# A change to a kernel

A Trainium2 kernel in raw Bass. Each change is traced through the code before it is run; then its result is given, and at the end why.

## The inputs

The reference program's inputs, by name, type and shape:

~~~text
L0_attn_x: float32 [2, 1024, 128]
L0_attn_Wq: float32 [128, 128]
L0_attn_Wk: float32 [128, 128]
L0_attn_Wv: float32 [128, 128]
L0_attn_Wbeta: float32 [128, 32]
L0_attn_bbeta: float32 [32]
L0_attn_Wo: float32 [128, 128]
L0_attn_bo: float32 [128]
L0_attn_ln_gamma: float32 [128]
L0_attn_ln_beta: float32 [128]
L0_ffn_router_w: float32 [8, 128]
L0_ffn_w1: float32 [8, 128, 512]
L0_ffn_w2: float32 [8, 512, 128]
L0_c: float32 [2, 128]
L0_wmod: float32 [128, 768]
~~~

## The kernel

This version passes the check below. Parts that the changes do not touch are left out, as marked.

~~~python
import numpy as np
import concourse.bass as bass
from concourse import mybir
from contextlib import ExitStack
F32 = mybir.dt.float32
BF16 = mybir.dt.bfloat16
U32 = mybir.dt.uint32
ALU = mybir.AluOpType
ACT = mybir.ActivationFunctionType
AX = mybir.AxisListType
P = 128
B, S, DM = 2, 1024, 128
# ... lines 13 to 16 left out
TOPK = 2
# ... lines 18 to 25 left out
GROUPS = B * GPB
# ... lines 27 to 40 left out
CM = CAP - 1
CT = CM // P
ARENA = 21248
ROWS = 12 * 512
FA = (CT + 1) // 2
CH = 1 + FA * P
NHALF = [(0, CH), (CH, CAP - CH)]
FT = FF // P
UPS = [(f, n) for n in range(2) for f in range(FT)]
UPS_A = FT + 1
def last_at(e):
    return CT - 2 if e < NE - 1 else FA - 1
_widths = [("ident", P), ("gk", NSUB * P), ("own", P), ("cq", P), ("ck", P), ("kbias", NSUB),
# ... lines 54 to 63 left out
def constants():
# ... lines 65 to 68 left out
    c[:, COL["ident"]] = np.eye(P)
# ... lines 70 to 104 left out
        self.sem, self.per, self.ahead = sem, per, per if ahead else 0
    def now(self, step, k=None):
        return step * self.per + (self.ahead + (self.per if k is None else k))
    def before(self, step, k=None):
# ... lines 109 to 117 left out
def program(nc, x_d, wall_d, wo_d, rows_d, rwt_d, w1_d, w2_d, ct_d, wmod_d, const_d, bo_d, out_d):
# ... lines 119 to 129 left out
    with ctx:
        def sb(name, shape, dt=F32):
            return ctx.enter_context(nc.sbuf_tensor(name, shape, dt))
        def sem(name):
            return ctx.enter_context(nc.semaphore(name))
# ... lines 135 to 141 left out
        K = {n: const[:, s] for n, s in COL.items()}
        ident = K["ident"]
# ... lines 144 to 181 left out
        X = sb("X", [P, GROUPS, TG * DM])
# ... lines 183 to 251 left out
        xb = carve(2, CT, RW)
# ... lines 253 to 260 left out
        meta = sb("meta", [P, 2, CT, 2])
        orow = carve(2, CT, DM)
        yb = carve(GROUPS, TG, TOPK, DM)
        ys = carve(GROUPS, TG, DM)
        yo = carve(GROUPS, TG, DM)
        yt = carve(GROUPS, TG, DM)
        row_gate = carve(CT, DM)
        gate_d = carve(DM)
        last_gate = carve(DM)
        row_id = sb("row_id", [P, CT])
        second = sb("second", [P, CT])
# ... lines 272 to 274 left out
        ps = ctx.enter_context(nc.psum_tensor("ps", [P, 8, 512], F32))
        S_ps = ps[:, 0:NHG, 0:P]
        D_ps = ps[:, 0:NHG, P:2 * P]
        T0 = ps[:, 0, :]
        T4 = ps[:, 4, :]
        T5 = ps[:, 5, :]
        T6 = ps[:, 6, :]
        T7 = ps[:, 7, :]
        O_ps = ps[:, 6, 0:H * E1]
        Z_ps = ps[:, 4, 0:TG * HC]
        T7_top = ps[:, 7, 256:512]
        U_ps = ps[:, 7, 0:2 * BPT * PW].rearrange("p (a j w) -> p a j w", a=2, w=PW)
# ... lines 287 to 319 left out
        raw_done = event("raw_done", TG)
        zclamp = event("z_clamp", 1)
        zexp = event("z_exp", 1)
        rate_done = event("rate_done", 1)
        sum_ps = event("block_rates_ps", 1)
        sums_done = event("block_rates", 1)
        expo_ps = event("exponents_ps", 2)
        fk_done = event("fk_done", 1)
        ex_done = event("ex_done", 1, "act")
        fq_done = event("fq_done", 1)
        rope_a = event("rope_products", 4 * TG)
        rot_done = event("rot_done", 2)
        rexp_done = event("rexp_done", 1)
        phi_done = event("phi_done", 1)
        qi_done = event("qi_done", TG)
        ks_done = event("ks_done", TG)
        v1_done = event("v1_done", 1)
        vx_done = event("vx_done", BPT)
        tq = event("q_T_ps", 1)
        tfq = event("fq_T_ps", 1)
        tk = event("k_T_ps", 1)
        tfk = event("fk_T_ps", 1)
        tqi = event("qi_T_ps", 2)
        qx_done = event("qx_done", 1)
        fqx_done = event("fqx_done", 1)
        kT_done = event("kT_done", 1)
        fkT_done = event("fkT_done", 1)
        qiT_done = event("qiT_done", 2)
        scored = event("heads_scored", TG, "pe")
        s_copied = event("s_copied", TG, "act")
        w_done = event("weights_done", TG, "dve")
        u_ps = event("u_ps", TG)
        st_done = event("state_done", 2 * NB, "dve")
        sbd_done = event("state_masked", TG)
        att_ps = event("attention_ps", TG, "pe")
        den_done = event("den_done", TG)
        rden_done = event("rden_done", TG)
        y_done = event("y_done", TG, "dve")
        yT_ps = event("yT_ps", 1)
        yT_done = event("yT_done", 1)
        o_ps = event("wo_ps", 1, "pe")
        z3_done = event("z3_done", TG)
        x2_done = event("x2_done", TG)
        n2_done = event("n2_done", TG)
        n2T = event("n2T_ps", 1)
        h2T_done = event("h2T_done", 1)
        h2_ps = event("h2_rows_ps", 1)
        row_done = event("h2_rows", 2, "act")
        s_gated_h, s_resid = sem("gated_h2"), sem("input_with_gated_h2")
        lg_ps = event("logits_ps", 1)
        mx_done = event("top_done", TG)
        ix_done = event("top_index", TG)
        choice_steps = event("choice_steps", 3)
        count_done = event("group_counted", 2)
        rk_ps = event("rank_ps", 1)
        slot_steps = event("slot_steps", 4, "dve")
        idx_done = event("slot_index", 1)
        dl_done = event("logit_gap", 1)
        de_done = event("gap_exp", 1)
        wrow_done = event("row_weights", 4)
        prow_done = event("row_ids", 1)
        s_scat = sem("dispatched_rows")
        w1_in = [event(f"w1_in{u}", 16) for u in range(2)]
        w2_in = [event(f"w2_in{u}", 16) for u in range(2)]
        xb_in = [event(f"xb_in{u}", 16) for u in range(2)]
        s_lastx, s_lastT, s_lastT_sb = sem("last_in"), sem("last_T"), sem("last_T_sb")
        bT_ps = [event(f"slots_T_ps{u}", 1) for u in range(2)]
        bT_done = [event(f"slots_T{u}", 3, "dve") for u in range(2)]
        meta_done = [event(f"slot_meta{u}", 1) for u in range(2)]
        up_ps = [event(f"up_ps{u}", 2 * FT, "pe") for u in range(2)]
        hid_done = [event(f"hidden{u}", 2 * FT, "act") for u in range(2)]
        r_ps = [event(f"rows_ps{u}", CT, "pe") for u in range(2)]
        last_done = [event(f"last_products{u}", FT, "dve") for u in range(2)]
        r_done = [event(f"rows_done{u}", CT + 1, "dve") for u in range(2)]
        osc = [event(f"rows_out{u}", 16 * CT) for u in range(2)]
        outs_left = [event(f"outs_left{u}", 1, "sp") for u in range(2)]
        s_lastO, s_lastR, s_lastS = sem("last_out_T"), sem("last_out_rows"), sem("last_rows_out")
        s_yb = [sem(f"pairs_in{g}") for g in range(GROUPS)]
        s_yt = [sem(f"tokens_in{g}") for g in range(GROUPS)]
        gates_done = event("row_gates", CT + 2)
# ... lines 400 to 405 stand in the diff
            return Part(g, g, 0, TG, (T6, T7, T4, T7_top, ps[:, 3, :] if g < GROUPS - 2 else T4))
        half_a = Part(GROUPS - 1, GROUPS - 1, 0, TG // 2, (T4, T5, T4, T4, T5))
        half_b = Part(GROUPS - 1, GROUPS, TG // 2, TG, (T6, T7, T6, T6, T7))
        def rope_table(name, g, lo, hi):
            v = K[name].rearrange("p (g t d) -> p g t d", g=GROUPS, t=TG)[:, g, lo:hi, :]
            return v.unsqueeze(2).to_broadcast([P, hi - lo, 2 * H, ROPE_HALF])
        def logit_bank(g):
            return Z_ps if g else T6[:, 0:TG * HC]
        def decay_banks(g):
            return (T4, T5) if g else (ps[:, 1, :], T0)
        def proj_bank(g, t):
            return ps[:, 5 - t % 2 if g else 4 + t % 2, :]
        def row_bank(u, a):
            return ps[:, 6 + (u * CT + a) % 2, :]
        def rows_made(e, a):
            return a + 1 + (a > last_at(e))
        def id_table(name, p):
            return K[name].rearrange("p (g t k) -> p g t k", g=GROUPS, k=TOPK)[:, p.g, p.lo:p.hi]
        block = ctx.enter_context(nc.Block())
        def apart(eng):
            eng.sem_inc(s_apart, 1)
        def start_ahead(eng, who):
            for e in ahead_of[who]:
                eng.sem_inc(e.sem, e.ahead)
        @block.sync
        def _(sp):
            sp.dma_start(X[:, 0].rearrange("p (t c) -> p t c", c=DM), x_v[0]).then_inc(s_x0, 16)
            sp.dma_start(cT[:], ct_d).then_inc(s_c, 16)
            sp.dma_start(vec_row[:], rows_d).then_inc(s_vec, 16)
            sp.dma_start(wmod[:], wmod_d).then_inc(s_wmod, 16)
            sp.dma_start(const[:, 0:P], const_d[:, 0:P]).then_inc(s_ident, 16)
            sp.dma_start(wall[:], wall_d).then_inc(s_wall, 16)
            sp.dma_start(const[:, P:NCONST], const_d[:, P:NCONST]).then_inc(s_const, 16)
            sp.dma_start(wo[:], wo_d).then_inc(s_small, 16)
            sp.dma_start(rwt[:], rwt_d).then_inc(s_small, 16)
            sp.dma_start(bo_col[:], bo_d).then_inc(s_bo, 16)
            sp.dma_start(X[:, 1:].rearrange("p g (t c) -> p (g t) c", c=DM),
                         x_d.rearrange("b (t p) c -> p (b t) c", p=P)[:, TG:, :]).then_inc(s_x, 16)
            start_ahead(sp, "sp")
            sp.wait_ge(s_fillms, 3)
            for n in range(12):
                sp.dma_start(disp_d[512 * n:512 * n + 512, :].rearrange("(p a) c -> p (a c)", a=4),
                              fill[:].rearrange("p a c -> p (a c)")).then_inc(s_filled, 16)
            def clear_pairs(lo, hi):
                for n in range(lo, hi):
                    sp.dma_start(pair_d[1024 * n:1024 * n + 1024, :].rearrange("(p a) c -> p (a c)", a=8), zero[:]).then_inc(s_cleared, 16)
            def first_weights(u):
                sp.dma_start(w1t[:, u, :], w1_v(u)).then_inc(w1_in[u].sem, 16)
                sp.dma_start(w2t[:, u], w2_v(u)).then_inc(w2_in[u].sem, 16)
            sp.wait_ge(att_ps.sem, att_ps.now(0))
            clear_pairs(0, 2)
            sp.wait_ge(att_ps.sem, att_ps.now(1, 1))
            clear_pairs(2, 4)
            sp.wait_ge(h2_ps.sem, h2_ps.now(0))
            clear_pairs(4, 6)
            sp.wait_ge(att_ps.sem, att_ps.now(2, 1))
            first_weights(0)
            sp.wait_ge(att_ps.sem, att_ps.now(3, 1))
            first_weights(1)
            sp.wait_ge(s_scat, 16 * GROUPS * TG * TOPK)
            def slots(e):
                return disp_d[bass.ds(e * CAP, CM), :].rearrange("(p a) c -> p (a c)", a=CT)
            sp.dma_start(xb[:, 0, :, :].rearrange("p a c -> p (a c)"), slots(0)).then_inc(xb_in[0].sem, 16)
            sp.dma_start(lastx[:], disp_d[0:NE * CAP, :].rearrange("(e s) c -> e s c", s=CAP)[:, CM, :]).then_inc(s_lastx, 16)
            sp.dma_start(xb[:, 1, :, :].rearrange("p a c -> p (a c)"), slots(1)).then_inc(xb_in[1].sem, 16)
            def next_slots(u, i):
                sp.wait_ge(bT_ps[u].sem, bT_ps[u].now(i))
                sp.wait_ge(meta_done[u].sem, meta_done[u].now(i))
                sp.dma_start(xb[:, u, :, :].rearrange("p a c -> p (a c)"), slots(i * 2 + (u + 2))).then_inc(xb_in[u].sem, 16)
            def outs_gone(u, i):
                sp.wait_ge(osc[u].sem, osc[u].now(i))
                sp.sem_inc(outs_left[u].sem, 1)
            for i in range(NE // 2 - 1):
                next_slots(0, i)
                sp.wait_ge(up_ps[0].sem, up_ps[0].now(i))
                sp.dma_start(w1t[:, 0, :], w1_v(i * 2 + 2)).then_inc(w1_in[0].sem, 16)
                next_slots(1, i)
                sp.wait_ge(r_ps[0].sem, r_ps[0].now(i))
                sp.dma_start(w2t[:, 0], w2_v(i * 2 + 2)).then_inc(w2_in[0].sem, 16)
                outs_gone(0, i)
# ... lines 486 to 490 left out
            sp.wait_ge(osc[0].sem, osc[0].now(NE // 2 - 1) + 16)
            for g in range(GROUPS):
                sp.dma_start(yb[:, g].rearrange("p t k c -> p (t k c)"), pair_v[g]).then_inc(s_yb[g], 16)
            sp.wait_ge(osc[1].sem, osc[1].now(NE // 2 - 1))
            sp.wait_ge(s_lastS, 16)
            for g in SYNC_OUT:
                sp.dma_start(yt[:, g].rearrange("p t c -> p (t c)"), token_v[g]).then_inc(s_yt[g], 16)
            for g in SYNC_OUT:
                sp.wait_ge(s_yo, g + 1)
                sp.dma_start(out_v[g], yo[:, g]).then_inc(s_out, 16)
            sp.wait_ge(s_out, 16 * GROUPS)
        @block.gpsimd
        def _(pool):
# ... lines 504 to 526 left out
            def residual_bias(g):
                pool.wait_ge(n1_done.sem, n1_done.now(g))
                pool.wait_ge(s_tables, 3)
                x_ = rows_of(X, g)
                g_.tensor_tensor(x_, x_, group_table(attn_b, g), ALU.add).then_inc(xb_done.sem, 1)
# ... lines 532 to 559 left out
            def rows_out(u, i, lo, hi):
                for a in range(lo, hi):
                    pool.wait_ge(r_done[u].sem, r_done[u].now(i, rows_made(2 * i + u, a)))
                    apart(pool)
                    pool.indirect_dma_start(pair_d, bass.IndirectOffsetOnAxis(ap=meta[:, u, a, 0:1].bitcast(U32), axis=0),
                                            orow[:, u, a, :], None, bounds_check=PAIRS + NTOK - 1, oob_is_err=False).then_inc(osc[u].sem, 16)
            pool.wait_ge(s_cleared, 16 * 6)
            for i in range(NE // 2 - 1):
                rows_out(0, i, 0, CT)
                rows_out(1, i, 0, CT)
            rows_out(0, NE // 2 - 1, 0, CT)
            def last_rows_out(n):
# ... lines 572 to 574 left out
                pool.indirect_dma_start(pair_d, bass.IndirectOffsetOnAxis(ap=last_idx[:, n:n + 1], axis=0),
                                        lastR[:, n, :], None, bounds_check=PAIRS + NTOK - 1, oob_is_err=False).then_inc(osc[0].sem if n == 0 else s_lastS, 16)
            last_rows_out(0)
            rows_out(1, NE // 2 - 1, 0, FA)
            last_rows_out(1)
            rows_out(1, NE // 2 - 1, FA, CT)
        @block.scalar
        def _(act):
# ... lines 583 to 601 left out
            def normalised(g):
                act.wait_ge(s_shift, min(g + 1, 3))
                at = bass.ds(g + 1, 1)
                for t in range(TG):
                    a_.activation(n1[:, t, :], rows_of(X, g)[:, t, :], ACT.Identity, bias=shift[:, at, t],
# ... lines 607 to 773 left out
            for i in range(NE // 2):
                for u in range(2):
                    for k, (f, n) in enumerate(UPS):
# ... lines 777 to 781 left out
                        a_.activation(hid[:, u, f, c0:c0 + cn], ps[:, k % 4, 0:cn], ACT.Silu).then_inc(hid_done[u].sem, 1)
            act.wait_ge(osc[1].sem, osc[1].now(NE // 2 - 1))
            act.wait_ge(s_lastS, 16)
            for g in SCALAR_OUT:
                act.dma_start(yt[:, g].rearrange("p t c -> p (t c)"), token_v[g]).then_inc(s_yt[g], 16)
            for g in SCALAR_OUT:
                act.wait_ge(s_yo, g + 1)
                act.dma_start(out_v[g], yo[:, g]).then_inc(s_out, 16)
        @block.vector
        def _(dve):
# ... lines 792 to 803 left out
            def layernorm(src, at, done, first, lo=0, hi=TG, ready=None):
# ... lines 805 to 813 left out
                v_.tensor_scalar(ve[:, at, lo:hi], mv[:, at, lo:hi, 1], LN_EPS, None, ALU.add).then_inc(done, 1)
            def rows_of(v, g):
                return v[:, bass.ds(g, 1), :].rearrange("p g (t c) -> p (g t) c", c=DM)
            def statistics(g):
                dve.wait_ge(s_x if g else s_x0, 16)
                layernorm(rows_of(X, g), g + 1, stats_a.sem, g * (2 * TG + 1))
# ... lines 820 to 837 left out
            def rotated(g):
# ... lines 839 to 841 left out
                v_.scalar_tensor_tensor(rv[:, :, 0, :], flat(m1), 1.0, flat(m2), ALU.add, ALU.subtract).then_inc(rot_done.sem, 1)
                v_.scalar_tensor_tensor(rv[:, :, 1, :], flat(m3), 1.0, flat(m4), ALU.add, ALU.add).then_inc(rot_done.sem, 1)
# ... lines 844 to 865 left out
            def states(g, t, first=False):
                dve.wait_ge(u_ps.sem, u_ps.now(g, t + 1))
                for j in range(BPT):
                    n = BPT * t + j
                    for a in range(2):
# ... lines 871 to 881 left out
                        v_.scalar_tensor_tensor(state[:, (n + 1) % NB, a, :], state[:, n, a, :], dec[:, g % 2, at:at + 1],
                                                U_ps[:, a, j, :], ALU.mult, ALU.add).then_inc(st_done.sem, 1)
# ... lines 884 to 901 left out
            def normed(g, t):
                dve.wait_ge(att_ps.sem, att_ps.now(g, t + 1))
                ov_ = O_ps.rearrange("p (h e) -> p h e", e=E1)
                v_.tensor_scalar(den[:, t, :], ov_[:, :, DH], DEN_EPS, None, ALU.add).then_inc(den_done.sem, 1)
# ... lines 906 to 909 left out
            def own_norm(p):
# ... lines 911 to 917 left out
                for t in p.tiles:
                    dve.wait_ge(z3_done.sem, z3_done.now(p.g, t + 1))
                    x_ = rows_of(X, p.g)[:, t, :]
                    v_.scalar_tensor_tensor(x_, z3[:, t, :], rstd[:, 0, t:t + 1], x_, ALU.mult, ALU.add).then_inc(x2_done.sem, 1)
            def second_statistics(p):
                layernorm(rows_of(X, p.g), 0, stats_b.sem, stats_b.now(p.g, p.stats + 2 * p.n + 1), p.lo, p.hi,
                          ready=lambda t: (x2_done.sem, x2_done.now(p.g, t + 1)))
            def second_norm(p):
                dve.wait_ge(rstd_done.sem, rstd_done.now(p.step, 2))
                for t in p.tiles:
                    v_.tensor_scalar(n2[:, t, :], rows_of(X, p.g)[:, t, :], mv[:, 0, t, 0:1], rstd[:, 0, t:t + 1], ALU.subtract, ALU.mult).then_inc(n2_done.sem, 1)
            def choice(p):
# ... lines 930 to 945 left out
                v_.tensor_tensor(msk[:, at], oh[:, at, 0, :], oh[:, at, 1, :], ALU.add).then_inc(choice_steps.sem, 1)
            def counted(p):
                dve.wait_ge(choice_steps.sem, choice_steps.now(p.step, 3))
                v_.tensor_reduce(group_count[:], msk[:, p.lo:p.hi].rearrange("p t e -> p e t"), AX.X, ALU.add).then_inc(count_done.sem, 1)
                dve.wait_ge(count_done.sem, count_done.now(p.step, 1))
                v_.tensor_tensor(pre[:, p.step + 1, :], pre[:, p.step, :], group_count[:], ALU.add).then_inc(count_done.sem, 1)
            def slot(p):
# ... lines 953 to 957 left out
                v_.tensor_reduce(rk[:, at], rm[:, at], AX.X, ALU.add).then_inc(slot_steps.sem, 1)
                dve.wait_ge(slot_steps.sem, slot_steps.now(p.step, 2))
                v_.tensor_scalar(ov[:, at], rk[:, at], float(CAP), 1e6, ALU.is_ge, ALU.mult).then_inc(slot_steps.sem, 1)
                v_.scalar_tensor_tensor(sl[:, at], ef[:, at], float(CAP), rk[:, at], ALU.mult, ALU.add).then_inc(slot_steps.sem, 1)
                dve.wait_ge(slot_steps.sem, slot_steps.now(p.step, 4))
                v_.tensor_tensor(idx[:, p.g, at], sl[:, at], ov[:, at], ALU.add).then_inc(idx_done.sem, 1)
            def weights(p):
                at = slice(p.lo, p.hi)
                dve.wait_ge(de_done.sem, de_done.now(p.step))
                v_.tensor_scalar(dp[:, at], de[:, at], 1.0, None, ALU.add).then_inc(wrow_done.sem, 1)
# ... lines 968 to 974 left out
                v_.tensor_tensor(row[:, p.g, at, :, DM:DM + 1].bitcast(U32).rearrange("p t k o -> p t (k o)"), shifted[:, at],
                                 id_table("pid", p), ALU.add).then_inc(prow_done.sem, 1)
            def residual(g):
# ... lines 978 to 982 left out
                x_ = rows_of(X, g)
                v_.tensor_tensor(x_, x_, gh[:], ALU.add).then_inc(s_resid, 1)
                dve.wait_ge(s_resid, g + 1)
            def gate_tables():
# ... lines 987 to 993 left out
                for n in range(2):
                    v_.scalar_tensor_tensor(gates[:, :, n, :], gsign[:, :, n, :], -1.0, gabs[:, :, n, :], ALU.add, ALU.mult).then_inc(s_gate, 1)
# ... lines 996 to 1075 left out
            v_.tensor_scalar(c_s[:], c_e[:], 1.0, None, ALU.add).then_inc(s_cs, 1)
# ... lines 1077 to 1085 left out
            v_.tensor_copy(vecs[:], ps[:, 1, 0:ROWV]).then_inc(s_vecs, 1)
            def modulation(n, bank):
                j = 2 * n
                mc = ps[:, bank, 0:2 * B].rearrange("p (j b) -> p j b", b=B)
# ... lines 1090 to 1093 left out
                v_.tensor_scalar(modc[:, j + 1:j + 2, :], modc[:, j + 1:j + 2, :], 1.0, None, ALU.add).then_inc(s_modc_sb, 1)
# ... lines 1095 to 1101 left out
            v_.tensor_copy(ident_b[:], ident).then_inc(s_trib, 1)
# ... lines 1103 to 1111 left out
            v_.tensor_copy(mod_b[:].rearrange("p b n c -> p (b n c)"), ps[:, 2, :]).then_inc(s_gate, 2)
# ... lines 1113 to 1132 left out
                dve.wait_ge(s_lastT, 1)
                v_.tensor_copy(lastT[:, 0:NE], T6[:, 0:NE]).then_inc(s_lastT_sb, 1)
                dve.wait_ge(s_lastT_sb, 2)
            def slots_T(u, i, e):
                dve.wait_ge(bT_ps[u].sem, bT_ps[u].now(i))
                dve.wait_ge(up_ps[u].sem, up_ps[u].before(i))
                v_.tensor_copy(bT[:, u, 1:513], T4).then_inc(bT_done[u].sem, 1)
                v_.tensor_copy(bT[:, u, 513:CAP], T5[:, 0:P]).then_inc(bT_done[u].sem, 1)
                if isinstance(e, int) and e == 0:
                    last_slots()
                v_.tensor_copy(bT[:, u, 0:1], lastT[:, e:e + 1] if isinstance(e, int) else lastT[:, bass.ds(e, 1)]).then_inc(bT_done[u].sem, 1)
            def slot_meta(u, i):
                dve.wait_ge(xb_in[u].sem, xb_in[u].now(i))
                dve.wait_ge(outs_left[u].sem, outs_left[u].before(i))
                v_.tensor_copy(meta[:, u], xb[:, u, :, DM:RW]).then_inc(meta_done[u].sem, 1)
            def last_indices():
                dve.wait_ge(s_lastx, 16)
                v_.tensor_copy(last_id[:], lastx[:, DM:DM + 1].bitcast(U32)).then_inc(s_prep, 1)
                dve.wait_ge(s_prep, 1)
                for n in range(2):
                    v_.tensor_tensor(last_idx[:, n:n + 1], last_id[:], K["skip_last"][0:NE, n:n + 1], ALU.add).then_inc(s_prep, 1)
                v_.tensor_tensor(last_b[:], last_id[:], K["batch_at"][0:NE, :], ALU.is_ge).then_inc(s_prep, 1)
                v_.tensor_tensor(gate_d, gate_b[:, 1, 0, :], gate_b[:, 0, 0, :], ALU.subtract).then_inc(s_prep, 1)
                v_.memset(lastO[:], 0.0).then_inc(s_prep, 1)
                dve.wait_ge(s_prep, 6)
                v_.scalar_tensor_tensor(last_gate[0:NE], gate_d[0:NE], last_b[:], gate_b[0:NE, 0, 0, :], ALU.mult, ALU.add).then_inc(s_prep, 1)
            def row_gates(u, i):
                e = 2 * i + u
                second_batch = PAIRS + NTOK // B if e == NE - 1 else PAIRS // B
                dve.wait_ge(meta_done[u].sem, meta_done[u].now(i))
                v_.tensor_copy(row_id[:], meta[:, u, :, 0].bitcast(U32)).then_inc(gates_done.sem, 1)
                dve.wait_ge(gates_done.sem, gates_done.now(e, 1))
                v_.tensor_scalar(second[:], row_id[:], float(second_batch), None, ALU.is_ge).then_inc(gates_done.sem, 1)
                dve.wait_ge(gates_done.sem, gates_done.now(e, 2))
                for a in range(CT):
                    v_.scalar_tensor_tensor(row_gate[:, a, :], gate_d, second[:, a:a + 1], gate_b[:, 0, 0, :], ALU.mult, ALU.add).then_inc(gates_done.sem, 1)
            def rows(u, i, lo, hi):
                for a in range(lo, hi):
                    dve.wait_ge(gates_done.sem, gates_done.now(2 * i + u, a + 3))
                    dve.wait_ge(r_ps[u].sem, r_ps[u].now(i, a + 1))
                    v_.scalar_tensor_tensor(orow[:, u, a, :], row_bank(u, a)[:, 0:P], meta[:, u, a, 1:2], row_gate[:, a, :],
                                            ALU.mult, ALU.mult).then_inc(r_done[u].sem, 1)
            def last_products(u, i):
                dve.wait_ge(w2_in[u].sem, w2_in[u].now(i))
                dve.wait_ge(hid_done[u].sem, hid_done[u].now(i, 1))
                v_.tensor_scalar(last_p[:, u], w2t[:, u, 0, :], hid[:, u, 0, 0:1], None, ALU.mult).then_inc(last_done[u].sem, 1)
                for f in range(1, FT):
                    dve.wait_ge(last_done[u].sem, last_done[u].now(i, f))
                    dve.wait_ge(hid_done[u].sem, hid_done[u].now(i, f + 1))
                    v_.scalar_tensor_tensor(last_p[:, u], w2t[:, u, f, :], hid[:, u, f, 0:1], last_p[:, u], ALU.mult, ALU.add).then_inc(last_done[u].sem, 1)
            def last_out(u, i):
                at = i * 2 + u
                v_.tensor_copy(lastO[:, at:at + 1] if isinstance(i, int) else lastO[:, bass.ds(at, 1)],
                               row_bank(u, last_at(at))[:, P:P + 1]).then_inc(r_done[u].sem, 1)
            def expert(u, i, after):
                row_gates(u, i)
                last_products(u, i)
                rows(u, i, 0, FA)
                if after:
                    slot_meta(*after[:2])
                    slots_T(*after)
                rows(u, i, FA, CT - 1)
                last_out(u, i)
            slots_T(0, 0, 0)
            slot_meta(0, 0)
            last_indices()
            for i in range(NE // 2 - 1):
                expert(0, i, (1, i, i * 2 + 1))
                rows(0, i, CT - 1, CT)
                expert(1, i, (0, i + 1, i * 2 + 2))
                rows(1, i, CT - 1, CT)
            i = NE // 2 - 1
            expert(0, i, (1, i, NE - 1))
            rows(0, i, CT - 1, CT)
            row_gates(1, i)
            dve.wait_ge(s_prep, 7)
            dve.wait_ge(s_lastO, 1)
            v_.scalar_tensor_tensor(lastR[:, 0, :], T4[0:NE, 0:P], lastx[:, DM + 1:RW], last_gate[0:NE], ALU.mult, ALU.mult).then_inc(s_lastR, 1)
            last_products(1, i)
            rows(1, i, 0, FA)
# ... lines 1213 to 1235 stand in the diff
            start_ahead(pe, "pe")
            pe.wait_ge(s_vec, 16)
            pe.wait_ge(s_ms, 4)
            mm(ps[:, 1, 0:ROWV], ones_row[:], vec_row[:], start=True, stop=True).then_inc(s_vecp, 1)
            pe.wait_ge(s_wmod, 16)
            pe.wait_ge(s_csilu, 1)
            def modulation(bank, js):
                for n, j in js:
                    f = mm(ps[:, bank, n * B:(n + 1) * B], wmod[:, j * DM:(j + 1) * DM], c_silu[:], start=True, stop=True)
                f.then_inc(s_modc, 1)
            modulation(0, ((0, 0), (1, 1)))
            pe.wait_ge(s_ident, 16)
            pe.wait_ge(s_wall, 16)
            def tr(out, in_, **kw):
                return nc.tensor.transpose(out, in_, ident[0:in_.shape[0], 0:in_.shape[0]])
            def keep_streaming(bank, n):
                for _ in range(n):
                    mm(bank.rearrange("p (n c) -> p n c", c=P), ident_b[:], later_b[:].unsqueeze(1).to_broadcast([P, 4, P]), start=True, stop=True)
            def norm_T(g):
                for t in range(TG):
                    pe.wait_ge(n1_done.sem, n1_done.now(g, t + 1))
                    f = tr((T5 if g else T4)[:, t * P:(t + 1) * P], n1[:, t, :])
                f.then_inc(n1T.sem, 1)
            def logit_bias(g):
                mm(logit_bank(g), ones_row[:], bias_row[:], start=True, stop=False, skip_group_check=True)
            def decay_logits(g):
                pe.wait_ge(hT_done.sem, hT_done.now(g))
                for t in range(TG):
                    f = mm(logit_bank(g)[:, t * HC:(t + 1) * HC], hT[:, t * P:(t + 1) * P], wall[:, 3 * DM:WALL], start=False, stop=True,
                           skip_group_check=True)
                f.then_inc(logits.sem, 1)
            def project(g, lo, hi):
                pe.wait_ge(hT_done.sem, hT_done.now(g))
                for t in range(lo, hi):
                    if t >= 2:
                        pe.wait_ge(raw_done.sem, raw_done.now(g, t - 1))
                    elif t and g == 1:
                        pe.wait_ge(zclamp.sem, zclamp.now(g))
                    mm(proj_bank(g, t)[:, 0:3 * DM], hT[:, t * P:(t + 1) * P], wall[:, 0:3 * DM], start=True, stop=True).then_inc(proj.sem, 1)
            def exponents(g):
                if g:
                    pe.wait_ge(raw_done.sem, raw_done.now(g))
                pe.wait_ge(rate_done.sem, rate_done.now(g))
                rv = rate[:].rearrange("p t h -> p (t h)")
                across, within = decay_banks(g)
                mm(across[:, 448:448 + BPT], rv, K["blk"], start=True, stop=True).then_inc(sum_ps.sem, 1)
                for i in range(NSUB):
                    f = mm(within[:, i * TG * HC:(i + 1) * TG * HC], K["gk"][:, i * P:(i + 1) * P], rv, start=True, stop=True)
                f.then_inc(expo_ps.sem, 1)
                pe.wait_ge(sums_done.sem, sums_done.now(g))
                for i, n in enumerate(("own", "cq", "ck")):
                    mm(across[:, i * TG * HC:(i + 1) * TG * HC], K[n], rv, start=True, stop=True)
                mm(across[:, 3 * TG * HC:3 * TG * HC + TG * 2 * BPT], K["spread"], sums[:].rearrange("p a b -> p (a b)"),
                   start=True, stop=True).then_inc(expo_ps.sem, 1)
            def query_T(g):
                pe.wait_ge(phi_done.sem, phi_done.now(g))
                if g:
                    pe.wait_ge(dec_done.sem, dec_done.now(g))
                for t in range(TG):
                    f = tr(T4[:, t * P:(t + 1) * P], phi[:, t, 0:H, :].rearrange("p h d -> p (h d)"))
                f.then_inc(tq.sem, 1)
            def query_factors_T(g):
                pe.wait_ge(fk_done.sem, fk_done.now(g))
                pe.wait_ge(fq_done.sem, fq_done.now(g))
                fqv = fq[:].rearrange("p (t h) i -> p t (h i)", t=TG)
                for t in range(TG):
                    f = tr(T5[:, t * P:(t + 1) * P], fqv[:, t, :])
                f.then_inc(tfq.sem, 1)
            def key_T(g, banks=(T4, T5)):
                if banks[0] is T4:
                    pe.wait_ge(qx_done.sem, qx_done.now(g))
                for t in range(TG):
                    f = tr(banks[0][:, t * P:(t + 1) * P], phi[:, t, H:2 * H, :].rearrange("p h d -> p (h d)"))
                f.then_inc(tk.sem, 1)
                if banks[1] is T5:
                    pe.wait_ge(fqx_done.sem, fqx_done.now(g))
                else:
                    pe.wait_ge(fk_done.sem, fk_done.now(g))
                for t in range(TG):
                    f = tr(banks[1][:, t * P:(t + 1) * P], fk[:, t].rearrange("p h i -> p (h i)"))
                f.then_inc(tfk.sem, 1)
            def decayed_query_T(g):
# ... lines 1318 to 1320 left out
                for a in range(2):
                    for t in range(TG):
                        f = tr(ps[:, 4 + a, t * P:(t + 1) * P], qi[:, t, a * HALF:(a + 1) * HALF].rearrange("p h c d -> p (h c d)"))
                    f.then_inc(tqi.sem, 1)
            def attention(g, t):
# ... lines 1326 to 1328 left out
                for h in range(H):
                    for j in range(BPT):
                        r = slice(j * BLK, (j + 1) * BLK)
                        mm(O_ps[r, h * E1:(h + 1) * E1], wts[r, t % 2, h, :], v1[r, g % 2, t, h, :], start=(h == 0), stop=False,
# ... lines 1333 to 1336 left out
                for j in range(BPT):
                    for a in range(2):
                        f = mm(O_ps[j * BLK:(j + 1) * BLK, a * SW:(a + 1) * SW], qiT[:, a, t * P + j * BLK:t * P + (j + 1) * BLK],
                               sbd[:, t % 2, j, a, :], start=False, stop=True, skip_group_check=True, tile_position=(0, j * BLK))
                f.then_inc(att_ps.sem, 1)
            def adds(g, t, first=False):
# ... lines 1343 to 1351 left out
                for a in range(2):
                    for c in range(HALF // HP):
                        h = a * HALF + c * HP
                        f = mm(U_ps[c * 32:(c + 1) * 32, a, :, :], ks[:, t, h:h + HP].rearrange("p h c d -> p (h c d)"),
                               vx[:, g % 2, t, :, h * E1:h * E1 + PW], start=True, stop=True, tile_position=(0, c * 32))
                f.then_inc(u_ps.sem, 1)
            def scores(g, t):
                pe.wait_ge(w_done.sem, w_done.now(g, t) if t else w_done.before(g))
                apart(pe)
                def head_groups(w, j, st, mv_, **kw):
                    at = w * P
                    for hg in range(NHG):
                        r = slice(hg * 32, hg * 32 + 32)
                        f = mm(ps[j * BLK:(j + 1) * BLK, hg, at:at + P], st(r), mv_(r),
                               skip_group_check=True, tile_position=(hg * 32, j * BLK), **kw)
                    return f
                for hg in range(NHG):
                    mm(ps[:, hg, 0:P], ident_b[:], later_b[:], start=True, stop=False, skip_group_check=True)
# ... lines 1370 to 1384 left out
            def input_back(p):
# ... lines 1386 to 1388 left out
                for t in p.tiles:
                    mm(p.T_o[:, t * P:(t + 1) * P], h_keep[:, t * P:(t + 1) * P], ident, start=(t == p.lo), stop=False,
                       is_transpose=True, skip_group_check=True)
            def out_project(p):
                pe.wait_ge(yT_done.sem, yT_done.now(p.step))
                for t in p.tiles:
                    f = mm(p.T_o[:, t * P:(t + 1) * P], yT[:, t * P:(t + 1) * P], wo[:], start=False, stop=True,
# ... lines 1396 to 1402 left out
            def route(p):
                pe.wait_ge(h2T_done.sem, h2T_done.now(p.step))
                for t in p.tiles:
                    f = mm(p.T_l[:, t * NE:(t + 1) * NE], h2T[:, t * P:(t + 1) * P], rwt[:], start=True, stop=True)
# ... lines 1407 to 1410 left out
            def ranks(p):
# ... lines 1412 to 1415 left out
                mm(at(p.lo), tri_b[:], msk[:, p.lo:p.hi].rearrange("p t e -> p (t e)"), start=True, stop=False, skip_group_check=True)
                for t in range(p.lo, p.hi - 1):
                    mm(at(t + 1).rearrange("p (t e) -> p t e", e=NE), ones_b[:],
                       msk[:, t:t + 1, :].to_broadcast([P, p.hi - t - 1, NE]), start=False, stop=False, skip_group_check=True)
                mm(at(p.lo).rearrange("p (t e) -> p t e", e=NE), ones_b[:],
                   pre[:, p.step:p.step + 1, :].to_broadcast([P, p.n, NE]), start=False, stop=True, skip_group_check=True).then_inc(rk_ps.sem, 1)
            def pe_body(g, more):
# ... lines 1423 to 1436 left out
                if more:
# ... lines 1438 to 1467 left out
                    keep_streaming(ps[:, 0, :], 2)
# ... lines 1469 to 1471 left out
                    else:
                        keep_streaming(ps[:, 0, :], 5)
                else:
# ... lines 1475 to 1482 left out
                    keep_streaming(ps[:, 0, :], 4)
# ... lines 1484 to 1490 left out
                    keep_streaming(ps[:, 0, :], 12)
                    second_T(half_b)
                    keep_streaming(ps[:, 0, :], 3)
                    route(half_b)
                    keep_streaming(ps[:, 0, :], 5)
                    ranks(half_b)
                    keep_streaming(ps[:, 0, :], 52)
# ... lines 1498 to 1504 left out
            for b in range(B):
                for n, j in enumerate((2, 5)):
                    f = mm(ps[:, 2, (2 * b + n) * DM:(2 * b + n + 1) * DM], c_rep[:, b, :], wmod[:, j * DM:(j + 1) * DM], start=True, stop=True)
# ... lines 1508 to 1510 left out
            keep_streaming(ps[:, 3, :], 4)
            exponents(0)
            pe.wait_ge(s_small, 32)
            keep_streaming(ps[:, 3, :], 2)
# ... lines 1515 to 1518 left out
            keep_streaming(ps[:, 3, :], 5)
# ... lines 1520 to 1525 left out
            decayed_query_T(0)
            scores(0, 1)
            adds(0, 1)
            attention(0, 0)
            keep_streaming(T4, 2)
            norm_T(1)
            logit_bias(1)
            decay_logits(1)
            project(1, 0, TG)
            for g in range(GROUPS - 1):
                pe_body(g, True)
            pe_body(GROUPS - 1, False)
            def slots_T(u, i):
                pe.wait_ge(xb_in[u].sem, xb_in[u].now(i))
                if u:
                    pe.wait_ge(bT_done[0].sem, bT_done[0].now(i))
                else:
                    pe.wait_ge(bT_done[1].sem, bT_done[1].before(i))
                for a in range(CT):
                    f = tr(ps[:, 4 + a // 4, (a % 4) * P:(a % 4 + 1) * P], xb[:, u, a, 0:DM])
                f.then_inc(bT_ps[u].sem, 1)
            def up(u, i, lo, hi):
                if lo == 0:
                    pe.wait_ge(w1_in[u].sem, w1_in[u].now(i))
                    pe.wait_ge(bT_done[u].sem, bT_done[u].now(i))
                for k in range(lo, hi):
                    f, n = UPS[k]
                    c0, cn = NHALF[n]
                    if k >= 4:
                        pe.wait_ge(hid_done[u].sem, hid_done[u].now(i, k - 3))
                    elif u:
                        pe.wait_ge(hid_done[0].sem, hid_done[0].now(i, 5 + k))
                    else:
                        pe.wait_ge(hid_done[1].sem, hid_done[1].before(i, 5 + k))
                    mm(ps[:, k % 4, 0:cn], w1t[:, u, f * P:(f + 1) * P], bT[:, u, c0:c0 + cn], start=True, stop=True).then_inc(up_ps[u].sem, 1)
            def down(u, i, lo, hi):
                if lo == 0:
                    pe.wait_ge(w2_in[u].sem, w2_in[u].now(i))
                for a in range(lo, hi):
                    if a >= 2:
                        pe.wait_ge(r_done[u].sem, r_done[u].now(i, rows_made(2 * i + u, a - 2)))
                    else:
                        made_ = CT + (a if a + 1 < 2 else 1)
                        if u:
                            pe.wait_ge(r_done[0].sem, r_done[0].now(i, made_))
                        else:
                            pe.wait_ge(r_done[1].sem, r_done[1].before(i, made_))
                    for f in range(FT):
                        pe.wait_ge(hid_done[u].sem, hid_done[u].now(i, UPS.index((f, int(a >= FA))) + 1))
                        m = mm(row_bank(u, a)[:, 0:P], hid[:, u, f, 1 + a * P:1 + (a + 1) * P], w2t[:, u, f, :], start=(f == 0), stop=(f == FT - 1))
                    if a == last_at(2 * i + u):
                        pe.wait_ge(last_done[u].sem, last_done[u].now(i))
                        m = mm(row_bank(u, a)[:, P:P + 1], last_p[:, u], ones_col[:], start=True, stop=True)
                    m.then_inc(r_ps[u].sem, 1)
            def expert(u, i, after):
                up(u, i, 0, UPS_A)
                down(u, i, 0, FA)
                if after:
                    slots_T(*after)
                up(u, i, UPS_A, len(UPS))
                down(u, i, FA, CT - 1)
            slots_T(0, 0)
            pe.wait_ge(s_lastx, 16)
            tr(T6[:, 0:NE], lastx[:, 0:DM]).then_inc(s_lastT, 1)
            keep_streaming(ps[:, 0, :], 4)
            for i in range(NE // 2 - 1):
                expert(0, i, (1, i))
                down(0, i, CT - 1, CT)
                expert(1, i, (0, i + 1))
                down(1, i, CT - 1, CT)
            i = NE // 2 - 1
            expert(0, i, (1, i))
            down(0, i, CT - 1, CT)
            up(1, i, 0, 1)
            pe.wait_ge(r_done[0].sem, r_done[0].now(i, rows_made(NE - 2, CT - 2) + 1))
            tr(T4[0:NE, 0:P], lastO[:]).then_inc(s_lastO, 1)
            up(1, i, 1, UPS_A)
            down(1, i, 0, FA)
            up(1, i, UPS_A, len(UPS) - 1)
            pe.wait_ge(r_done[1].sem, r_done[1].now(i, rows_made(NE - 1, FA - 1) + 1))
# ... lines 1606 to 1611 stand in the diff
    from concourse.bass_utils import run_bass_kernel_spmd as _run
    a = {k: np.asarray(v) for k, v in inputs.items()}
    arrays = {
        "x": a["L0_attn_x"],
        "wall": np.concatenate([a["L0_attn_Wq"], a["L0_attn_Wk"], a["L0_attn_Wv"], a["L0_attn_Wbeta"]], axis=1),
        "wo": a["L0_attn_Wo"],
        "rows": np.concatenate([a["L0_attn_bo"], a["L0_attn_ln_gamma"], a["L0_attn_ln_beta"], a["L0_attn_bbeta"]])[None, :],
        "rwt": a["L0_ffn_router_w"].T,
        "w1": a["L0_ffn_w1"],
        "w2": a["L0_ffn_w2"],
        "ct": a["L0_c"].T,
        "wmod": a["L0_wmod"],
        "constants": constants(),
        "bo": a["L0_attn_bo"][:, None],
    }
    arrays = {f"in_{k}": np.ascontiguousarray(v) for k, v in arrays.items()}
    nc = _bacc.Bacc("TRN2", target_bir_lowering=False, num_devices=1)
    args = [nc.dram_tensor(n, v.shape, mybir.dt.from_np(v.dtype), kind="ExternalInput").ap() for n, v in arrays.items()]
    out = nc.dram_tensor("out", _OUT[0], F32, kind="ExternalOutput").ap()
    program(nc, *args, out)
    r = _run(nc, [arrays], core_ids=[0])
    return r.results[0]["out"]
~~~

## The check

Each version is built for the chip and then run in the instruction-level simulator with its race detector on. The run must end, and the outputs must be finite and agree with the reference within bounds. A version can fail by a data race, a semaphore race, a deadlock, NaN or inf, wrong values, a read of memory that it has not written, or a refusal by the build. The simulator fills memory that was never written with NaN and refuses most reads of bytes that still belong to an earlier tile.

## Change 1, to the kernel above

~~~diff
--- before.py
+++ after.py
@@ -400,6 +400,7 @@
         s_prep = sem("last_rows_prepared")
         s_ys, s_yo = sem("pairs_combined"), sem("out_ready")
         s_out = sem("out_written")
+        s_sum = sem("sums_of_second_batch")
         def made(n, a):
             return 2 * (n - 1) + a + 1
         def whole(g):
@@ -1213,23 +1214,24 @@
             last_out(1, i)
             dve.wait_ge(s_lastO, 2)
             v_.scalar_tensor_tensor(lastR[:, 1, :], T5[0:NE, 0:P], lastx[:, DM + 1:RW], last_gate[0:NE], ALU.mult, ALU.mult).then_inc(s_lastR, 1)
-            rows(1, i, FA, CT - 1)
+            rows(1, i, FA, CT)
             def pair_sums(g):
                 dve.wait_ge(s_yb[g], 16)
                 v_.tensor_tensor(ys[:, g], yb[:, g, :, 0, :], yb[:, g, :, 1, :], ALU.add).then_inc(s_ys, 1)
             def with_input(g):
                 dve.wait_ge(s_ys, 2 * g + 1)
                 v_.tensor_tensor(ys[:, g].rearrange("p t c -> p (t c)"), ys[:, g].rearrange("p t c -> p (t c)"), X[:, g], ALU.add).then_inc(s_ys, 1)
-            pair_sums(0)
-            rows(1, i, CT - 1, CT)
-            with_input(0)
-            for g in range(1, GROUPS):
+            dve.wait_ge(s_lastS, 16)
+            for g in range(GROUPS // 2):
                 pair_sums(g)
                 with_input(g)
             for g in range(GROUPS):
-                dve.wait_ge(s_ys, 2 * g + 2)
+                if g < GROUPS // 2:
+                    dve.wait_ge(s_ys, 2 * g + 2)
+                else:
+                    dve.wait_ge(s_sum, g - GROUPS // 2 + 1)
                 dve.wait_ge(s_yt[g], 16)
-                v_.tensor_tensor(yo[:, g], ys[:, g], yt[:, g], ALU.add).then_inc(s_yo, 1)
+                v_.tensor_tensor(yo[:, g], ys[:, g] if g < GROUPS // 2 else ps[:, g, :].rearrange("p (t c) -> p t c", c=DM), yt[:, g], ALU.add).then_inc(s_yo, 1)
         @block.tensor
         def _(pe):
             mm = nc.tensor.matmul
@@ -1606,6 +1608,14 @@
             tr(T5[0:NE, 0:P], lastO[:]).then_inc(s_lastO, 1)
             up(1, i, len(UPS) - 1, len(UPS))
             down(1, i, FA, CT)
+            for g in range(GROUPS // 2, GROUPS):
+                total = ps[:, g, :].rearrange("p (t c) -> p t c", c=DM)
+                if g == GROUPS // 2:
+                    pe.wait_ge(hid_done[1].sem, hid_done[1].now(i))
+                mm(total, ident, X[:, g].rearrange("p (t c) -> p t c", c=DM), start=True, stop=False)
+                pe.wait_ge(s_yb[g], 16)
+                mm(total, ident, yb[:, g, :, 0, :], start=False, stop=False)
+                mm(total, ident, yb[:, g, :, 1, :], start=False, stop=True).then_inc(s_sum, 1)
 _OUT = ((B, S, DM), "float32")
 def kernel(**inputs):
     import concourse.bacc as _bacc
~~~

### Trace

1. The diff in order.
 - A new semaphore `s_sum`.
 - DVE tail: `rows(1, i, FA, CT - 1)` becomes `rows(1, i, FA, CT)`, and the later `rows(1, i, CT - 1, CT)` goes.
 - DVE tail: a new `dve.wait_ge(s_lastS, 16)`; `pair_sums` and `with_input` run only for g below GROUPS // 2.
 - DVE output loop: for later g it waits `s_sum` and reads `ps[:, g, :]` in place of `ys[:, g]`.
 - PE tail: for g from GROUPS // 2, three matmuls through `ident` into bank g, reading `X[:, g]` and `yb[:, g]`, with one increment of `s_sum`.

2. Sizes. S = 1024, B = 2 and P = 128 give 2048 tokens. The full-bank view `ps[:, g, :].rearrange("p (t c) -> p t c", c=DM)` gives 512 / 128 = 4 tiles, which matches `yt[:, g]` if TG = 4. `T4[:, t * P:(t + 1) * P]` over TG tiles of one bank and `clear_pairs` with 6 × 1024 = 6144 rows (2048 × 2 pairs plus 2048 tokens) agree. So GROUPS = 4, and the new groups are 2 and 3 in banks 2 and 3. `bT[:, u, 513:CAP]` takes `T5[:, 0:P]`, so CAP = 641, CT = 5, FA = 3, CH = 385.

3. Moved row. Does doing row 4 of the last expert earlier stall anything? `rows` waits `r_ps[1].now(i, 5)`, which PE increments in `down(1, i, FA, CT)`. For a = 4 PE waits `r_done[1].now(i, rows_made(NE - 1, 2))`. `last_at(NE - 1)` = FA - 1 = 2, so `rows_made` is 3. DVE has reached 3 after `rows(1, i, 0, FA)`. For a = 3, `rows_made(NE - 1, 1)` = 2. Both counts come from work that DVE did before this point. The new matmuls follow `down` on the PE queue, so they do not delay it. Row 4 needs `gates_done` a + 3 = 7 = CT + 2, which `row_gates(1, i)` gives. `r_done` counts 3 rows, `last_out`, then rows 3 and 4: 4, 5, 6. `rows_made(NE - 1, 4)` = 6 is what `rows_out` awaits. It closes.

4. `dve.wait_ge(s_lastS, 16)`. Who raises it? `last_rows_out(1)` increments `s_lastS` by 16 on the Pool queue. Before it stand `last_rows_out(0)` and `rows_out(1, NE // 2 - 1, 0, FA)`. The latter needs `r_done[1]` up to `rows_made(NE - 1, 2)` = 3, already given. The two last-row DMAs use `lastR[:, 0]` and `lastR[:, 1]`, which DVE makes before the wait. The opening lines of `last_rows_out` are left out; the printed writes they must depend on precede the wait. `rows_out(1, ..., FA, CT)` comes after on Pool and needs only rows that DVE now makes before the wait. There is no cycle. One DMA raises `s_lastS`, and the full 16 is awaited; the Trainium skill's DMA page says only the full 16 means that all data landed. More waiters for the full 16 on this counter, which is never lowered, do no harm.

5. The input of `yb`. Sync waits `osc[0].now(NE // 2 - 1) + 16`, then loads all four `yb[:, g]`, each with its own `s_yb[g]`. The extra 16 is from `last_rows_out(0)`, which needs nothing from the new matmuls. PE waits `s_yb[2]` before its first read of `yb[:, 2]`, and `s_yb[3]` for group 3. DVE waits `s_yb[0]` and `s_yb[1]` in `pair_sums`. No group is read unwaited, and no printed write touches `yb` afterwards.

6. `s_ys` counts. `pair_sums(0)` gives 1, `with_input(0)` waits 1 and gives 2, `pair_sums(1)` gives 3, `with_input(1)` waits 3 and gives 4. The output loop waits 2 and 4 for g = 0 and 1. For g = 2 and 3 it waits `s_sum` at 1 and 2. PE is the only incrementer, and the tensor engine page of the Trainium skill states that matmuls complete in program order. A value of 1 can therefore only be bank 2's, and 2 adds bank 3's.

7. Does PE read `X[:, 2]` and `X[:, 3]` without a wait on their writer? The last writer printed is `residual(g)`: `v_.tensor_tensor(x_, x_, gh[:], ALU.add).then_inc(s_resid, 1)` then `dve.wait_ge(s_resid, g + 1)`. Its call is in left-out lines, but the DVE stream from `slots_T(0, 0, 0)` on is printed, except the opening of `last_slots`, and shows none, so it precedes. DVE therefore passes the `s_resid` wait before it issues the copies that increment `bT_done[0]`, and PE waits `bT_done[u].now(i)` in `up`. The chain DVE write, `s_resid`, `bT_done`, PE reaches the new read. After that X is only read, by `with_input` for groups 0 and 1. No race here.

8. Banks 2 and 3. `up` writes `ps[:, k % 4, 0:cn]`, and ScalarE reads the same bank in the Silu, then increments `hid_done[1]`. The two may be busy with the last trips. PE waits `hid_done[1].now(i)` before the bank 2 matmul, with i = NE // 2 - 1 and k left at the full `per` of 2 * FT. Every Silu of the last expert has completed, including those on bank 3, so the one wait at g = 2 suffices for both. Silus of expert NE - 2 come earlier in the same ScalarE queue, which is strict FIFO. `down` uses banks 6 and 7; the `lastO` transposes use T4 and T5.

9. Does DVE's read of bank 2 collide with PE? DVE reads it after `s_sum` ≥ 1, when its three matmuls are done; PE then writes bank 3 only. DVE reads bank 3 after 2, and no PE work follows. The PSUM page's rule against two engines in one bank at once is kept.

10. Accumulation. The X matmul has `start=True`, which per the PSUM page clears the bits of the bank's written quadrants; all 128 partitions and 512 columns are covered. The next two have `start=False` and add. No other group opens in the bank between them, and bank 3's group is a different zero region. Earlier `up` groups there had `start=True, stop=True`.

11. Operand legality. `ident` is 128 × 128 of `const`, already the moving operand and transpose identity on PE. X is F32 by `sb`; `yb` is a `carve` whose definition is left out, but 32-bit ids are bitcast out of sibling carves. The moving operand `yb[:, g, :, 0, :]` is [128, 4, 128] with a 256-element middle step, inside one partition's row, and its output is 512 fp32: exactly one bank. DVE's final add has one PSUM input and one SBUF input, within the limit of one PSUM tensor, and writes SBUF `yo`.

12. Value and NaN. Out = X + pair 0 + pair 1 + yt, as before, in another order of addition. An identity matmul spreads a NaN or inf over partitions, since zero times either is NaN. `pair_d` is fully zeroed first (`s_cleared` at 16 * 6 gates Pool), so dropped pairs are zero. X and the pair rows are finite in the passing version.

13. The output side: `s_yo` still rises once per g in order, and `s_yt[g]` is still awaited for every g. The added semaphore is one of a total not formable here; the limit is not shown to be near.

14. Weighing: no fault was found. The riskiest new access is the first matmul into bank 2, just after ScalarE used that bank; `pe.wait_ge(hid_done[1].sem, hid_done[1].now(i))` closes it. The unwaited read of X is closed by `s_resid` and `bT_done`. The forecast is that the version passes.

Verdict before the run: it passes the check (chance of passing: 89 in 100).

### Result

The version passed the check. It also gave the right result on a Trainium2 chip.

## Why change 1 passed

A near version failed with a semaphore race:

~~~text
SemaphoreRace: DVE (I-2753) waits for semaphore $235 rows_out1 >= 304, which can be met by Pool (I-537) (incremented it to 256), Pool (I-542) (incremented it to 272), Pool (I-547) (incremented it to 288), Pool (I-558) (incremented it to 304) and also by Pool (I-542) (incremented it to 272), Pool (I-547) (incremented it to 288), Pool (I-558) (incremented it to 304), Pool (I-563) (incremented it to 320): on hardware the wait may pass after either.
~~~

From that version to this one:

~~~diff
--- before.py
+++ after.py
@@ -1222,5 +1222,5 @@
                 dve.wait_ge(s_ys, 2 * g + 1)
                 v_.tensor_tensor(ys[:, g].rearrange("p t c -> p (t c)"), ys[:, g].rearrange("p t c -> p (t c)"), X[:, g], ALU.add).then_inc(s_ys, 1)
-            dve.wait_ge(osc[1].sem, osc[1].now(i, 16 * (CT - 1)))
+            dve.wait_ge(s_lastS, 16)
             for g in range(GROUPS // 2):
                 pair_sums(g)
~~~

The likeliest break was the new DVE wait in front of the sums. This version has `dve.wait_ge(s_lastS, 16)`. By the printed lines only `last_rows_out(1)` raises `s_lastS`, once, by 16, so exactly one increment can meet the wait.

The near version had `dve.wait_ge(osc[1].sem, osc[1].now(i, 16 * (CT - 1)))` there. With `i = NE // 2 - 1` and 16 * CT = 80 per step, the message's 304 is 240 + 64. The last expert's five scatters raise `osc[1]` from 240 to 320, and any four reach 304. The message names two such sets: I-537, I-542, I-547, I-558, and I-542, I-547, I-558, I-563. Pool issues the scatters in order, but the DMA page says completion is not ordered across engines. The full 320, awaited by sync and ScalarE, has one meaning.

Neither wait carries the data of the sums: `dve.wait_ge(s_yb[g], 16)` and `pe.wait_ge(s_yb[g], 16)` do. The new wait likely only places the sums later in time; a version without it was not run.

The PSUM risk is closed by `pe.wait_ge(hid_done[1].sem, hid_done[1].now(i))` ahead of bank 2, and by `s_sum`, raised in order by PE alone.

The trace in hindsight. The forecast was right. Step 4 decided it: one DMA raises `s_lastS` and the full 16 is awaited, which is just what the near version lacked. Its counts, and those in steps 2, 3, 6 and 8, hold on recount.

Step 11's "32-bit ids are bitcast out of sibling carves" is not shown: `meta` is made by `sb`, and the definitions of `row` and `lastx` are left out, so `yb` being fp32 was a guess. Step 7 relied on left-out calls of `residual`, bounded by the printed tail. Step 5 says nothing of the scatters on `osc[1]` from earlier odd experts, whose ordering before the `yb` loads is not in the printed lines.

The run settles these doubts for the checker, and the chip gave the right result.

To carry over. When a wait is added on a semaphore that several DMAs raise, check that its value is either the full total or reachable by one set of increments only. A partial count among scatters in flight together is a race even when one queue issues them in order.
